# A change to a kernel

A Trainium2 kernel in raw Bass. Each change is traced through the code before it is run; then its result is given, and at the end why.

## The inputs

From the reference program:

~~~python
kernel_name = 'mk_vit_tower_d2_tok_img256_r4_e4b103'
~~~

The reference program's inputs, by name, type and shape:

~~~text
x: float32 [4, 3, 224, 224]
L0_tok_ln1_g: float32 [192]
L0_tok_ln1_b: float32 [192]
L0_tok_W1: float32 [192, 64]
L0_tok_b1: float32 [64]
L0_tok_ln2_g: float32 [64]
L0_tok_ln2_b: float32 [64]
L0_tok_Wp1: float32 [64, 64]
L0_tok_bp1: float32 [64]
L0_tok_lnp_g: float32 [64]
L0_tok_lnp_b: float32 [64]
L0_tok_Wp2: float32 [64, 64]
L0_tok_bp2: float32 [64]
L0_attn_wq: float32 [64, 64]
L0_attn_wk: float32 [64, 64]
L0_attn_wv: float32 [64, 64]
L0_attn_wa: float32 [64, 128]
L0_attn_wg: float32 [64, 64]
L0_attn_wo: float32 [64, 64]
L0_attn_gn_weight: float32 [64]
L0_attn_gn_bias: float32 [64]
L0_attn_bias: float32 [64]
L0_ffn_sW1: float32 [64, 64]
L0_ffn_sb1: float32 [64]
L0_ffn_sW2: float32 [64, 128]
L0_ffn_sb2: float32 [128]
L0_ffn_sW3: float32 [128, 64]
L0_ffn_sb3: float32 [64]
L0_ffn_eW1: float32 [4, 64, 128]
L0_ffn_eb1: float32 [4, 128]
L0_ffn_eW2: float32 [4, 128, 64]
L0_ffn_eb2: float32 [4, 64]
L0_ffn_eW3: float32 [4, 64, 64]
L0_ffn_eb3: float32 [4, 64]
L0_ffn_gW: float32 [64, 4]
L0_ffn_gb: float32 [4]
L1_attn_Q: float32 [8, 32, 64]
L1_attn_K: float32 [8, 32, 64]
L1_attn_VO: float32 [8, 64, 64]
L1_ffn_router_w: float32 [8, 64]
L1_ffn_w1: float32 [8, 64, 64]
L1_ffn_b1: float32 [8, 64]
L1_ffn_w2: float32 [8, 64, 64]
L1_ffn_b2: float32 [8, 64]
~~~

## The kernel

This version passes the check below. Parts that the changes do not touch are left out, as marked.

~~~python
from contextlib import ExitStack
import numpy as np
import concourse.bass as bass
from concourse import mybir
from concourse.alu_op_type import AluOpType as ALU
F32 = mybir.dt.float32
F32R = mybir.dt.float32r
ACT = mybir.ActivationFunctionType
AX = mybir.AxisListType
B, C, IMG, PS = 4, 3, 224, 8
NP = IMG // PS
TOK = NP * NP
HALF = TOK // 2
HCOL = NP // 2
D = 64
# ... lines 16 to 19 left out
T = 112
NT = TOK // T
REST = HALF % T
OROWS = D + REST
HEADS, R = 8, 32
HG = 4
NH = B * HEADS
LEAD = 14
HEAD_HALVES = 2 * NT
RING = 3
# ... lines 30 to 34 left out
HROWS = 98
# ... lines 36 to 48 left out
    before = {t: t.n for t in per}
# ... lines 50 to 77 left out
def build(nc, x, table_a, table_b, out):
    ctx = ExitStack()
    with ctx:
# ... lines 81 to 95 left out
        mT = sb(ctx, "mT", [2 * NT, T], F32R)
# ... lines 97 to 139 left out
        VBs = sb(reg2, "VBs", [128, 4, 2 * D + 2])
        PT = sb(reg2, "PT", [T, NT, TOK])
        CT = sb(reg2, "CT", [128, HALF])
# ... lines 143 to 147 left out
        Ks = sb(reg2, "Ks", [HROWS, 4, TOK], F32R)
# ... lines 149 to 162 left out
        P = ctx.enter_context(nc.psum_tensor("P", [128, 8, 512], F32))
        def bank(n, w=HALF):
            return P[:, n, 0:w]
# ... lines 166 to 177 left out
            return rsm if S == 5 else rs
        TOK2, POOL3, GATE, MOE0, ATT, MOE1 = range(6)
        pixels_in, wa_in, wb_in = sem("pixels_in"), sem("wa_in"), sem("wb_in")
        xf_in = [sem(f"xf_in{b}") for b in range(B)]
        vec_step, act_step = sem("vec_step"), sem("act_step")
        pair_full, pair_done, turned_full, turned_done = sem("pair_full"), sem("pair_done"), sem("turned_full"), sem("turned_done")
        gate_full, gate_used, base_ready = sem("gate_full"), sem("gate_used"), sem("base_ready")
        out_full, out_done = sem("out_full"), sem("out_done")
        w1_full, w1_ready, wp1_full, wp1_ready = sem("w1_full"), sem("w1_ready"), sem("wp1_full"), sem("wp1_ready")
        eps_set, woy_ready, sel0_ready, sel1_ready = sem("eps_set"), sem("woy_ready"), sem("sel0_ready"), sem("sel1_ready")
        stats_ready, sd_ready, xn_ready = sem("stats_ready"), sem("sd_ready"), sem("xn_ready")
        turned, xT_ready, patch_full, t0_done = sem("turned"), sem("xT_ready"), sem("patch_full"), sem("t0_done")
        vo_full, vb_ready = sem("vo_full"), sem("vb_ready")
        bias_in, bias_full, rows0_cleared = sem("bias_in"), sem("bias_full"), sem("rows0_cleared")
        means_set, copied, rstd_full = sem("means_set"), sem("copied"), sem("rstd_full")
        centred, squared, var_full, rstd_ready, normed = (sem("centred"), sem("squared"), sem("var_full"),
                                                          sem("rstd_ready"), sem("normed"))
        main_full, silu_ready, h0_ready = sem("main_full"), sem("silu_ready"), sem("h0_ready")
        h_ready = sem("h_ready")
        rows_cleared, logits_read = sem("rows_cleared"), sem("logits_read")
        logits_out, logits_turned = sem("logits_out"), sem("logits_turned")
        logits_full, expo_in, expo_out, gates_ready = (sem("logits_full"), sem("expo_in"), sem("expo_out"),
                                                       sem("gates_ready"))
        hid_full, hid_done = sem("hid_full"), sem("hid_done")
        wbc_full, wbc_done, moe_full = sem("wbc_full"), sem("wbc_done"), sem("moe_full")
        qk_full, qk_hi, qk_lo = sem("qk_full"), sem("qk_hi"), sem("qk_lo")
        qk_raw, pool_hi, qk_split = sem("qk_raw"), sem("pool_hi"), sem("qk_split")
        xv_full, xv_done, ones_set = sem("xv_full"), sem("xv_done"), sem("ones_set")
        slot_in = [sem(f"slot_in{s}") for s in range(4)]
        value_in = [sem(f"value_in{s}") for s in range(4)]
        mrow_in = [sem(f"mrow_in{s}") for s in range(4)]
        max_full, max_done, mhl_ready = sem("max_full"), sem("max_done"), sem("mhl_ready")
        turn_full, turn_done = sem("turn_full"), sem("turn_done")
        st_full, exp_done, av_done, ctx_done = sem("st_full"), sem("exp_done"), sem("av_done"), sem("ctx_done")
        proj_full, proj_done = sem("proj_full"), sem("proj_done")
        added, summed, join_full = sem("added"), sem("summed"), sem("join_full")
        stored = [sem(f"stored{b}") for b in range(B)]
        block = ctx.enter_context(nc.Block())
        QK_ORDER = ((0, 0), (1, 0), (0, 1), (1, 1))
        FIRST_RING = ((0, 1), (2, 3))
        LATER_RING = ((3, 4), (5, 6))
        XV_BANK = 7
        BETWEEN = {0: (("qk", 1, 0),), 1: (("qk", 1, 1),), 2: (("qk", 1, 2),), 3: (("qk", 1, 3),), 4: (("qk", 2, 0),),
                   5: (("xv", 1), ("qk", 2, 1)), 6: (("qk", 2, 2),), 7: (("qk", 2, 3),), 9: (("qk", 3, 0),),
                   10: (("xv", 2), ("qk", 3, 1)), 11: (("qk", 3, 2),), 12: (("qk", 3, 3),), 13: (("xv", 3),)}
# ... lines 223 to 234 stand in the diff
        NROWS = len(EARLY) * NGT * 2
        OUT_PARTS = ((0, 4), (4, OC))
        ROWS_AT = 2
        def hid_index():
            index, n = {}, 0
            for b in range(B + 1):
                if b >= 1:
                    for p in range(E0 // 2):
                        for h in range(2):
                            index["l2", b - 1, p, h] = n
                            n += 1
                    for h in range(2):
                        index["s2", b - 1, h] = n
                        n += 1
                if b < B:
                    index["s1", b] = n
                    n += 1
                for e in range(E0):
                    if e == ROWS_AT and b >= 1:
                        index["wT", b - 1] = n
                        n += 1
                    if b < B:
                        for h in range(2):
                            index["l1", b, e, h] = n
                            n += 1
            return index
        HID = hid_index()
        WBC_BANKS = (5, 6)
        def hidden_pair(m):
            return 2 * (m % 2) if m < AHEAD else 0
        def gate_pair(m):
            return 0 if m > AHEAD + PAIRS and m % 2 else 2
        def block_bank(b, part):
# ... lines 268 to 276 stand in the diff
                engine.wait_ge(t0_done, GROUPS)
            elif S == POOL3:
                engine.wait_ge(main_full, b + 1)
            elif S == MOE0:
                engine.wait_ge(copied, B * (S - POOL3) + b + 1)
            else:
                engine.wait_ge(centred, 4 * (S - GATE) + b + 1)
        def bias_of(S):
            return biasc[:, S - POOL3:S - POOL3 + 1] if S in (POOL3, GATE) else None
        def squared_by_vector(S):
            return range(B // 2, B) if S == TOK2 else range(0)
        def rows_bank(S, b):
            return bank(4 + b if S == MOE0 else b)
        def var_bank(S):
            return {TOK2: 3, MOE0: 0}.get(S, 4)
        def rstd_bank(S, b):
            return bank(4 + b if S == TOK2 else b) if S != MOE0 else rows_bank(S, b)
        def main_bank(S, b):
            return bank((4 if S == GATE else 0) + (b + 1) % B)
        def round_of(S):
            return S + 1 + (S == MOE1)
        LN, EXP, SILU = "natural_log", "exp_and_others", "silu_and_others"
        rows = out.rearrange("b (k i h j cd) d -> b i k h j (cd d)", k=REP, i=NP, h=2, j=OJ)
        def store(queue, b, j):
            queue.wait_ge(out_done, 2 * b + 2)
            for k in range(REP):
                queue.dma_start(rows[b, :, k, :, j, :], OT[j * NP:(j + 1) * NP, b, :, :]).then_inc(stored[b], 16)
        @block.sync
        def _(sync):
            for b in range(B):
                sync.dma_start(X[b:T:B, :, :, :].rearrange("i c p w -> i c (p w)"),
                               x[b].rearrange("c (i p) w -> i c (p w)", p=PS)).then_inc(pixels_in, 16)
            sync.wait_ge(pixels_in, 16 * B)
            sync.dma_start(wa[:, EARLY_A:WIDTH_A], table_a[:, EARLY_A:WIDTH_A]).then_inc(wb_in, 16)
            sync.dma_start(wb[:, :], table_b).then_inc(wb_in, 16)
            def features_in(b):
                sync.wait_ge(normed, 4 * ATT + b + 1)
                for h in range(2):
                    sync.dma_start(XF[:, b, h * HALF:(h + 1) * HALF],
                                   xhat[h * D:(h + 1) * D, b, :]).then_inc(xf_in[b], 16)
            def fill_stacks(i, s, queries=0, keys=0):
                rows = slice(s * R, (s + 1) * R)
                if queries:
                    sync.wait_ge(qk_lo, queries)
                for dst, src in ((Qs[0:R, s, :], QKH[rows, 0, i, :]), (Qs[R:2 * R, s, :], QKH[rows, 0, i, :]),
# ... lines 322 to 325 left out
                for dst, src in ((Ks[0:R, s, :], QKH[rows, 1, i, :]), (Ks[R:2 * R, s, :], QKL[rows, 1, i, :]),
                                 (Ks[2 * R:3 * R, s, :], QKH[rows, 1, i, :])):
                    sync.dma_start(dst.bitcast(F32), src.bitcast(F32)).then_inc(slot_in[s], 16)
            def fill_values(b, group, s):
                sync.dma_start(XVs[:, s, :], XV[:, b, :, :].rearrange("p t d -> p (t d)")).then_inc(value_in[s], 16)
                sync.dma_start(VBs[:, s, :], VB[:, group * 4 + s, :]).then_inc(value_in[s], 16)
            def rows_to_stack(i, s):
                sync.wait_ge(turn_done, 4 * i + s + 1)
                for r in range(2):
                    sync.dma_start(Qs[96 + r:97 + r, s, :].bitcast(F32), mT[r * NT:(r + 1) * NT, :].bitcast(F32)).then_inc(mrow_in[s], 16)
# ... lines 336 to 349 left out
            def heads(i, b, group):
                for s in range(4):
                    sync.wait_ge(st_full, HEAD_HALVES * (4 * i + s + 1))
                    fill_stacks(i + 1, s)
                    rows_to_stack(i + (s >= 2), (s + 2) % 4)
                    sync.wait_ge(proj_full, 4 * i + s + 1)
# ... lines 356 to 371 left out
        def _(scalar):
# ... lines 373 to 438 left out
            def exponents(n):
# ... lines 440 to 442 left out
                elif n == 1:
# ... lines 444 to 451 left out
            for b in range(B + 1):
# ... lines 453 to 465 left out
                for e in range(E0):
                    if e == ROWS_AT and b >= 1:
                        hidden(("wT", c), wT0[:, :], ACT.Copy, rows=96)
# ... lines 469 to 473 left out
                if b == 2:
                    nc.scalar.preload_act_table_set(LN)
                    scalar.wait_ge(var_full, ATT + 1)
                    rstd(rs[0:R, :], P[0:R, 4, 0:HALF], eps[0:R, :])
            def project_high(n):
                q, g = QK_ORDER[n]
                for h in range(2):
                    scalar.wait_ge(qk_full, 2 * n + h + 1)
                    nc.scalar.activation(QKH[:, q, g, h * HALF:(h + 1) * HALF], bank(FIRST_RING[n % 2][h]), ACT.Copy)\
                      .then_inc(qk_hi, 1)
            def project_raw(b, n):
                q, g = QK_ORDER[n]
                m = RAW.index((b, n))
                for h in range(2):
                    scalar.wait_ge(qk_full, 8 * b + 2 * n + h + 1)
                    nc.scalar.activation(QKL[:, q, 2 * b + g, h * HALF:(h + 1) * HALF].bitcast(F32),
                                         bank(raw_banks(m)[h]), ACT.Copy).then_inc(qk_raw, 1)
            def values_out(b):
                scalar.wait_ge(xv_full, b + 1)
                nc.scalar.activation(XV[:, b, :, 0:D - 1],
                                     P[0:T, XV_BANK, 0:NT * D].rearrange("p (t d) -> p t d", d=D)[:, :, 0:D - 1],
                                     ACT.Copy).then_inc(xv_done, 1)
            nc.scalar.preload_act_table_set(LN)
            for n in range(2):
                project_high(n)
            for b in range(1, B):
                scalar.wait_ge(centred, 4 * (ATT - GATE) + b + 1)
                nc.scalar.activation(sq[:, b, :], bank(3 + b), ACT.Square).then_inc(squared, 1)
            scalar.wait_ge(var_full, ATT + 2)
            rstd(rs[:, :], bank(7), eps[:, :])
            for n in range(2, 4):
                project_raw(0, n)
            values_out(0)
            def max_rows(i, s, place):
                n, at = place
                scalar.wait_ge(turn_full, 4 * i + s + 1)
                nc.scalar.activation(mT[:, :], P[0:2 * NT, n, at:at + T], ACT.Copy).then_inc(turn_done, 1)
            for j in range(LEAD):
                if j == 8:
                    max_rows(0, 0, FIRST_ROWS)
                for kind, *at in BETWEEN.get(j, ()):
                    if kind == "qk":
                        project_raw(*at)
                    else:
                        values_out(*at)
# ... lines 519 to 531 stand in the diff
                nc.scalar.activation(gate1.e21[:, n], gate1.d21[:, n], ACT.Tanh, scale=-0.5).then_inc(expo_out, 1)
# ... lines 533 to 543 stand in the diff
                            nc.scalar.activation(sqm[:, b, :], bank(b), ACT.Square).then_inc(squared, 1)
                        nc.scalar.preload_act_table_set(LN)
                        scalar.wait_ge(var_full, FIRST_ROUND)
                        rstd(rsm[0:LAST * R, :], P[0:LAST * R, 0, 0:HALF], eps[0:LAST * R, :])
                    if final and s == 3:
                        half_distance(0)
                    context_out(n, first and s == 0)
            four_heads(0, first=True)
            repeat(scalar, 1, 7, {}, four_heads)
            four_heads(7, final=True)
            nc.scalar.preload_act_table_set("gelu_and_others")
            def gelu(m):
                scalar.wait_ge(pair_full, m + 1)
                n = hidden_pair(m)
                nc.scalar.activation(g1[:, m // PAIRS, m % PAIRS, :, :], P[:, n:n + 2, 0:HALF], ACT.Gelu,
                                     bias=Bt("mb1")[:, m % PAIRS:m % PAIRS + 1]).then_inc(pair_done, 1)
            for m in range(AHEAD):
                gelu(m)
            nc.scalar.preload_act_table_set(LN)
            scalar.wait_ge(var_full, FIRST_ROUND + 1)
            rstd(rsm[0:R, :], P[0:R, LAST_BANK, 0:HALF], eps[0:R, :])
            nc.scalar.preload_act_table_set("gelu_and_others")
            for m in range(AHEAD, TANH_AT):
                gelu(m)
            def rows_out_of(b, part):
                c0, c1 = OUT_PARTS[part]
                scalar.wait_ge(out_full, 2 * b + part + 1)
                nc.scalar.activation(OT[:, b, :, :].rearrange("p h (c d) -> p h c d", d=D)[:, :, c0:c1, :],
                                     P[0:OJ * NP, block_bank(b, part), 0:(c1 - c0) * 128].rearrange("p (c h d) -> p h c d", h=2, d=D),
                                     ACT.Copy).then_inc(out_done, 1)
            half_distance(1)
            rows_out_of(0, 0)
            gelu(TANH_AT)
            rows_out_of(0, 1)
            for b in range(1, B):
                for part in range(2):
                    rows_out_of(b, part)
            store(scalar, B - 1, 1)
        @block.gpsimd
        def _(pool):
            pool.wait_ge(t0_done, GROUPS)
            nc.gpsimd.memset(gate0.wsp[:, :, :].bitcast(F32), 0.0).then_inc(rows0_cleared, 1)
            for m, (b, n) in enumerate(RAW):
                for q, g in (QK_ORDER[n],):
                    for h in range(2):
# ... lines 589 to 602 left out
            for n in range(NH - 3):
# ... lines 604 to 615 left out
        def _(pe):
            def mm(dst, lhsT, rhs, start=True, stop=True, **more):
                return nc.tensor.matmul(dst, lhsT, rhs, start=start, stop=stop, **more)
# ... lines 619 to 672 left out
            def weights(b):
# ... lines 674 to 678 left out
                elif b == 1:
                    mm(P[:, 2, 0:128], A("wp2_t"), Bt("center"))
                    mm(P[:, 2, 128:256], A("wo_t"), Bt("center")).then_inc(wp1_full, 1)
                elif b == 2:
# ... lines 683 to 685 left out
            def folded(b):
# ... lines 687 to 690 left out
                elif b < B - 1:
# ... lines 692 to 731 left out
            def bank_of(key, first):
                k = HID[key]
                n, size = k % 4, 4
                if k - size >= first:
                    pe.wait_ge(hid_done, k - size + 1)
                elif k < size:
# ... lines 738 to 773 left out
            def project_pair(b, n):
                q, g = QK_ORDER[n]
                for h in range(2):
                    if (b, n) in RAW:
# ... lines 778 to 781 left out
                        elif m < 4:
# ... lines 783 to 816 left out
            for b in range(B):
# ... lines 818 to 824 left out
                elif b >= 1:
# ... lines 826 to 840 left out
                for h in range(2):
                    mm(P[h * D:(h + 1) * D, 7, 0:HALF], A("sw3"), s2[:, h, :], False, False, skip_group_check=True)
                for m in range(2, E0):
                    broadcast_gate(sel0r[:, 1, m - 2, :], wT0[:, :], E0 * b + m)
                if b == B - 1:
                    for n in range(2):
                        project_pair(0, n)
                for m in range(E0):
                    if m == 2 and b + 1 < B:
                        second_layer(b + 1, 0)
                    pe.wait_ge(wbc_done, E0 * b + m + 1)
                    h = m % 2
                    last = mm(P[h * D:(h + 1) * D, 7, 0:HALF], ew3[:, m // 2, :], h2[:, m // 2, h, :], False,
                              m // 2 == E0 // 2 - 1, skip_group_check=True)
                last.then_inc(moe_full, 1)
            centre(2)
            centre(3)
            variances(range(B), 7)
            for n in range(2, 4):
                project_pair(0, n)
            spread_rstd(range(1, B), ATT + 2)
            def turn_values(b):
                pe.wait_ge(xf_in[b], 32)
                if b == 0:
                    pe.wait_ge(ones_set, 1)
                    mm(P[0:OROWS, OUT_BANK, 0:NT * (D + 1)], Bt("mean", T)[:, 0:OROWS],
                       XV[:, 2:4, :, :].rearrange("p b t d -> p (b t d)")[:, 0:NT * (D + 1)])
                else:
                    pe.wait_ge(xv_done, b)
                if b >= 2:
                    pe.wait_ge(turn_done, 1)
                for t in range(NT):
                    last = nc.tensor.transpose(P[0:T, XV_BANK, t * D:(t + 1) * D], XF[:, b, t * T:(t + 1) * T],
                                               Bt("ident", D)[:, 0:D])
                last.then_inc(xv_full, 1)
            def max_half(i, s, t, c, bank_, back):
                half = HEAD_HALVES * (4 * i + s) + 2 * t + c
                if t == 0 and c == 0:
                    pe.wait_ge(slot_in[s], 96 * (i + 1))
                if back is not None:
                    pe.wait_ge(max_done, half - back + 1)
                mm(P[0:T, bank_, 0:HALF], Qs[0:96, s, t * T:(t + 1) * T], Ks[0:96, s, c * HALF:(c + 1) * HALF]).then_inc(max_full, 1)
            def max_turn(i, s, place):
                n, at = place
                pe.wait_ge(mhl_ready, 4 * i + s + 1)
# ... lines 886 to 907 stand in the diff
                last.then_inc(av_done, 1)
            def head_out(i, s, first, half):
                n, W = 4 * i + s, D + 1
                if half == 0:
                    pe.wait_ge(ctx_done, n + 1)
                    if not first:
                        pe.wait_ge(proj_done, n)
                    for k in range(2):
# ... lines 916 to 924 stand in the diff
                    pe.wait_ge(added, HEADS * (b + 1))
                else:
                    pe.wait_ge(summed, 1)
                for k in range(HALF // T):
                    for h in range(2):
                        mm(P[h * D:(h + 1) * D, n, k * T:(k + 1) * T], OUT[0:T, b, (2 * k + h) * D:(2 * k + h + 1) * D],
                           Bt("ident", T)[:, 0:T])
                for h in range(2):
                    own = slice(h * D, h * D + REST)
                    last = mm(P[h * D:(h + 1) * D, n, HALF - REST:HALF], OUT[own, b, (NT - 1) * D:NT * D], Bt("ident")[own, own])
                last.then_inc(join_full, 1)
            def centre_rows(b, n):
                pe.wait_ge(h_ready, 2 * B + b + 1)
                mm(bank(n), Bt("center"), H[:, b, :]).then_inc(centred, 1)
            def row_variances(images, n):
                for b in images:
                    pe.wait_ge(squared, B * MOE1 + b + 1)
                    pe.wait_ge(copied, B * (MOE1 - POOL3) + b + 1)
                    at = 0 if b == LAST else b * R
                    last = mm(P[at:at + R, n, 0:HALF], means[:, :], sqm[:, b, :])
                last.then_inc(var_full, 1)
            def spread_rows(images, n):
                pe.wait_ge(rstd_ready, FIRST_ROUND + (LAST in images))
                for b in images:
                    rows = slice(0, R) if b == LAST else slice(b * R, (b + 1) * R)
                    mm(bank(n + b % B if b != LAST else n), spread[rows, :], rsm[rows, :]).then_inc(rstd_full, 1)
            def router(images, n):
                for b in images:
                    pe.wait_ge(normed, 4 * MOE1 + b + 1)
                    at = 0 if b == LAST else b * R
                    last = mm(P[at:at + R, n, 0:HALF], Bt("router"), xhat[:, b, :])
                last.then_inc(logits_full, 1)
            def turn_router(images, n):
                rows = len(images) * R
                pe.wait_ge(logits_out, 2 + (LAST in images))
                for ct in range(NGT):
                    last = nc.tensor.transpose(P[0:GT, n, ct * rows:(ct + 1) * rows], gate1.lt[0:rows, ct * GT:(ct + 1) * GT],
                                               Bt("ident", rows)[:, 0:rows])
                last.then_inc(logits_turned, 1)
            def four_heads(i, first=False, final=False):
                for s in range(4):
                    ahead, more = (i + (s >= 2), (s + 2) % 4), not (final and s >= 2)
                    for u in range(NT):
                        if final and s == 2 and u in (0, 2, 4):
                            join(u // 2, u // 2)
                        if final and s == 3:
                            if u == 0:
                                spread_rows(EARLY, 0)
                            elif u == 2:
# ... lines 974 to 996 stand in the diff
            pe.wait_ge(qk_raw, 4)
            for j in range(LEAD):
                if j == 8:
                    pe.wait_ge(xv_done, 2)
                    max_turn(0, 0, FIRST_ROWS)
                for c in range(2):
                    max_half(0, j // 7, j % 7, c, (2 * j + c + 1) % RING, RING if j > 1 or (j, c) == (1, 1) else None)
                for kind, *at in BETWEEN.get(j, ()):
                    if kind == "qk":
                        project_pair(*at)
                    else:
                        turn_values(*at)
            pe.wait_ge(xv_done, B)
            pe.wait_ge(qk_raw, 2 * len(RAW))
            four_heads(0, first=True)
            repeat(pe, 1, 7, {}, four_heads)
            four_heads(7, final=True)
            mw1 = Bt("mw1").rearrange("p (e n) -> p e n", e=PAIRS)
            mw2 = Bt("mw2").rearrange("p (e n) -> p e n", e=PAIRS)
            def hidden_layer(m):
                if m == 0:
                    pe.wait_ge(logits_read, 1)
                if m == 1:
                    pe.wait_ge(exp_done, HEAD_HALVES * NH)
                if m >= 2:
                    pe.wait_ge(pair_done, m - 1 if m < AHEAD else m)
                if m == B * PAIRS - PAIRS:
                    pe.wait_ge(normed, 4 * MOE1 + B)
                for h in range(2):
                    rows = slice(h * D, (h + 1) * D)
                    last = mm(bank(hidden_pair(m) + h), mw1[rows, m % PAIRS, :], xhat[rows, m // PAIRS, :])
                last.then_inc(pair_full, 1)
            def rows_of_image(b):
                for ct in range(NGT):
                    last = nc.tensor.transpose(P[0:96, ROWS_BANKS[b], ct * GT:(ct + 1) * GT],
                                               gate1.wsp[:, rows_of_gates(ct, b), :].bitcast(F32), Bt("ident", GT)[:, 0:GT])
                last.then_inc(turned_full, 1)
            def gate_of(m):
                if m == 0:
                    pe.wait_ge(pair_done, AHEAD)
                elif m == AHEAD + PAIRS + 1:
                    pe.wait_ge(pair_done, B * PAIRS)
                elif m > AHEAD + PAIRS + 1:
                    pe.wait_ge(gate_used, m - 1)
                else:
                    pe.wait_ge(gate_used, m)
                if m % PAIRS == 0:
                    pe.wait_ge(turned_done, m // PAIRS + 1)
                for h in range(2):
                    last = mm(bank(gate_pair(m) + h), sel1r[:, m % PAIRS, h, :], wT1[:, m // PAIRS, :])
                last.then_inc(gate_full, 1)
            def turn_out(b, part):
                pe.wait_ge(h_ready, 3 * B + b + 1)
                if b or part:
                    pe.wait_ge(out_done, 2 * b + part if (b, part) != (LAST, 1) else 2 * b)
                c0, c1 = OUT_PARTS[part]
                for c in range(c0, c1):
                    w = OJ * NP
                    last = nc.tensor.transpose(P[0:w, block_bank(b, part), (c - c0) * 128:(c - c0 + 1) * 128], Y[:, b, c * w:(c + 1) * w],
                                               Bt("ident"))
                last.then_inc(out_full, 1)
# ... lines 1058 to 1063 stand in the diff
            rows_of_image(0)
            pe.wait_ge(ctx_done, NH)
            rows_of_image(1)
            join(LAST, LAST_BANK)
            pe.wait_ge(turned_done, 1)
            rows_of_image(2)
            hidden_layer(2)
            centre_rows(LAST, LAST_BANK)
            hidden_layer(3)
            hidden_layer(4)
            row_variances((LAST,), LAST_BANK)
            hidden_layer(5)
            gate_of(0)
# ... lines 1077 to 1083 stand in the diff
                    mm(bank(sums), mb2r[:, part, :], wT1[:, b, :], part == 0, False, skip_group_check=True)
                for p in range(PAIRS):
                    m = PAIRS * b + p
                    if m + 1 < B * PAIRS:
                        gate_of(m + 1)
                    if AHEAD + m < B * PAIRS:
                        hidden_layer(AHEAD + m)
                    if m == 2:
                        spread_rows((LAST,), LAST_BANK)
                    elif m == 4:
                        router((LAST,), LAST_BANK)
                    elif m == 6:
                        turn_router((LAST,), LAST_BANK)
                    elif m == 10:
                        pe.wait_ge(gates_ready, 3)
                        rows_of_image(LAST)
                    if m in (8, 9):
                        turn_out(0, m - 8)
                    elif m in (10, 11):
                        turn_out(1, m - 10)
                    elif m in (14, 15):
                        turn_out(2, m - 14)
                    pe.wait_ge(gate_used, m + 1)
                    for h in range(2):
                        last = mm(P[h * D:(h + 1) * D, sums, 0:HALF], mw2[:, p, :], g1[:, b, p, h, :], False,
                                  p == PAIRS - 1, skip_group_check=True)
                last.then_inc(moe_full, 1)
            for part in range(2):
                turn_out(B - 1, part)
        @block.vector
        def _(vector):
            steps = Tally()
            def own():
                vector.wait_ge(vec_step, steps.now())
            nc.vector.memset(eps[:, :], EPS).then_inc(eps_set, 1)
            nc.vector.memset(VB[:, :, :], 0.0).then_inc(vec_step, steps.one())
            nc.vector.memset(means[:, :], 0.0).then_inc(vec_step, steps.one())
            nc.vector.memset(XV[:, :, :, :], 1.0)
            nc.vector.memset(Ks[96:98, :, :].bitcast(F32), 1.0).then_inc(ones_set, 1)
            def pixels(g, q):
                return X.rearrange("p c r w -> p (c r) w")[:, :, bass.ds((q // 2 * HCOL + 2 * g + q % 2) * PS, PS)]
            def stats(g, p):
                for q in range(4):
                    nc.vector.bn_stats(bst[:, p, q, :], pixels(g, q)).then_inc(vec_step, steps.one())
            def moments(g, p):
# ... lines 1129 to 1288 left out
            for b in range(B):
# ... lines 1290 to 1297 left out
                    vector.wait_ge(copied, B * (ATT - POOL3) + 1)
                    nc.vector.tensor_tensor(sq[:, 0, :], xhat[:, 0, :], xhat[:, 0, :], ALU.mult).then_inc(squared, 1)
                elif b == 1:
                    vector.wait_ge(rstd_full, B * ATT + 1)
                    nc.vector.tensor_tensor(xhat[:, 0, :], xhat[:, 0, :], bank(4), ALU.mult).then_inc(normed, 1)
            for n, (q, g) in enumerate(QK_ORDER[0:2]):
                for h in range(2):
                    cols = (slice(None), q, g, slice(h * HALF, (h + 1) * HALF))
                    vector.wait_ge(qk_hi, 2 * n + h + 1)
                    nc.vector.tensor_tensor(QKL[cols], bank(FIRST_RING[n][h]), QKH[cols].bitcast(F32), ALU.subtract)\
                      .then_inc(qk_lo, 1)
            for b in range(1, B):
                vector.wait_ge(squared, B * ATT + b + 1)
                nc.vector.tensor_copy(xhat[:, b, :], bank(3 + b)).then_inc(copied, 1)
            for b in range(1, B):
                vector.wait_ge(rstd_full, B * ATT + b + 1)
                nc.vector.tensor_tensor(xhat[:, b, :], xhat[:, b, :], bank(3 + b), ALU.mult).then_inc(normed, 1)
            def row_max(i, s, t, c, n):
                vector.wait_ge(max_full, HEAD_HALVES * (4 * i + s) + 2 * t + c + 1)
                nc.vector.tensor_reduce(mx[:, s % 2, c, t:t + 1], bank(n)[0:T, :], AX.X, ALU.max)\
                  .then_inc(max_done, 1)
            def minus_max(i, s, turns):
                vector.wait_ge(max_done, 14 * (4 * i + s) + 14)
                nc.vector.tensor_tensor(mxf[:, :], mx[:, s % 2, 0, :], mx[:, s % 2, 1, :], ALU.max).then_inc(vec_step, steps.one())
                own()
                if not (isinstance(turns, int) and turns == 0):
                    vector.wait_ge(turn_full, turns)
                nc.vector.tensor_scalar(mhl[:, 0:NT], mxf[:, :], -1.0, None, ALU.mult).then_inc(vec_step, steps.one())
                own()
                nc.vector.scalar_tensor_tensor(mhl[:, NT:2 * NT], mxf[:, :], -1.0, mhl[:, 0:NT].bitcast(F32),
                                               ALU.mult, ALU.subtract).then_inc(mhl_ready, 1)
            def divide(i, s, first=False):
                got = P[0:OROWS, OUT_BANK, 0:NT * (D + 1)].rearrange("p (t d) -> p t d", d=D + 1)
                vector.wait_ge(proj_full, 4 * i + s + 1)
                nc.vector.reciprocal(zi[:, :], got[:, :, D]).then_inc(vec_step, steps.one())
                own()
                if s == 3:
                    vector.wait_ge(added, 4 * i + 1)
                elif s == 0 and not first:
                    vector.wait_ge(added, 4 * i)
                nc.vector.tensor_tensor(part[:, s % 3, :].rearrange("p (t d) -> p t d", d=D), got[:, :, 0:D],
                                        zi[:, :].unsqueeze(2).broadcast_to([OROWS, NT, D]), ALU.mult).then_inc(proj_done, 1)
            def four_heads(i, first=False, final=False):
                for s in range(4):
                    ahead, more = (i + (s >= 2), (s + 2) % 4), not (final and s >= 2)
# ... lines 1343 to 1349 stand in the diff
                        for b in EARLY:
                            join_rows(b, b)
                    if final and s == 3:
                        for b in EARLY:
                            normalised(b, b)
                        copy_router(EARLY, 0)
                    if not (first and s == 0):
                        divide(i if s else i - 1, (s - 1) % 4, first)
                    if final and s == 2:
                        for b in EARLY:
                            centred_rows(b, b)
            def operands():
                nc.vector.tensor_copy(sel1r[:, :, :, :], Bt("sel1", 96).rearrange("p (e h n) -> p e h n", e=PAIRS, h=2))\
                  .then_inc(sel1_ready, 1)
                split_weights(mb2r[:, 0, :], mb2r[:, 1, :], Bt("mb2", 96)).then_inc(sel1_ready, 1)
            def join_rows(b, n):
                vector.wait_ge(join_full, b + 1)
                nc.vector.tensor_tensor(H[:, b, :], bank(n), H[:, b, :], ALU.add).then_inc(h_ready, 1)
            def centred_rows(b, n):
                if b in EARLY:
                    vector.wait_ge(squared, B * MOE1 + b + 1)
                else:
                    vector.wait_ge(centred, 4 * (MOE1 - GATE) + b + 1)
                nc.vector.tensor_copy(xhat[:, b, :], bank(n)).then_inc(copied, 1)
                if b == LAST:
                    vector.wait_ge(copied, B * (MOE1 - POOL3) + b + 1)
                    nc.vector.tensor_tensor(sqm[:, b, :], xhat[:, b, :], xhat[:, b, :], ALU.mult).then_inc(squared, 1)
            def normalised(b, n):
                vector.wait_ge(copied, B * (MOE1 - POOL3) + b + 1)
                vector.wait_ge(rstd_full, B * MOE1 + b + 1)
                nc.vector.tensor_tensor(xhat[:, b, :], xhat[:, b, :], bank(n), ALU.mult).then_inc(normed, 1)
            def copy_router(images, n):
                rows = len(images) * R
                vector.wait_ge(logits_full, 2 + (LAST in images))
                nc.vector.tensor_copy(gate1.lt[0:rows, :], P[0:rows, n, 0:HALF]).then_inc(logits_out, 1)
            for j in range(LEAD):
                if j == 7:
                    minus_max(0, 0, 0)
                for c in range(2):
                    row_max(0, j // 7, j % 7, c, (2 * j + c + 1) % RING)
            minus_max(0, 1, 1)
            four_heads(0, first=True)
            repeat(vector, 1, 7, {steps: 4 * 3}, four_heads)
            four_heads(7, final=True)
            def route(images, bank_, stage):
# ... lines 1395 to 1437 left out
            def rows_in(b):
                vector.wait_ge(turned_full, b + 1)
                nc.vector.tensor_copy(wT1[:, b, :], P[0:96, ROWS_BANKS[b], 0:HALF]).then_inc(turned_done, 1)
# ... lines 1441 to 1443 left out
            vector.wait_ge(proj_done, NH)
            vector.wait_ge(added, NH - 1)
# ... lines 1446 to 1448 left out
            join_rows(LAST, LAST_BANK)
            rows_in(2)
            centred_rows(LAST, LAST_BANK)
# ... lines 1452 to 1458 left out
            for m in range(B * PAIRS):
# ... lines 1460 to 1465 left out
                if m == 3:
                    normalised(LAST, LAST_BANK)
                elif m == 5:
                    copy_router((LAST,), LAST_BANK)
                elif m in (7, 8, 9):
                    route((LAST,), LAST_BANK, m - 7)
                elif m == 10:
# ... lines 1473 to 1570 left out
~~~

## The check

Each version is built for the chip and then run in the instruction-level simulator with its race detector on. The run must end, and the outputs must be finite and agree with the reference within bounds. A version can fail by a data race, a semaphore race, a deadlock, NaN or inf, wrong values, a read of memory that it has not written, or a refusal by the build. The simulator fills memory that was never written with NaN and refuses most reads of bytes that still belong to an earlier tile. The race detector takes semaphore waits and drains, with what follows from them, as order. Queue order serves between TensorE's matmuls and transposes, except in the row-tile case below; on another engine it does not order a compute instruction's write after an earlier compute instruction's read, whatever the distance. It also counts as data races, when nothing orders them, two engines on one PSUM bank and 32-partition quadrant, reads included; two matmuls from different row tiles of one tiling mode into one bank and quadrant; and two Pool instructions in which different Q7 cores both read or both write the same 16 partitions, the cores being counted from each operand's start partition. A wait on an engine's compute instruction covers its earlier compute instructions. Most reads of SBUF or PSUM bytes last written under another tensor's name are refused, padding included.

## Change 1, to the kernel above

~~~diff
--- before.py
+++ after.py
@@ -223,12 +223,14 @@
         RAW = [(b, n) for b in range(B) for n in range(4) if b or n >= 2]
         def raw_banks(m):
             return FIRST_RING[m] if m < 2 else LATER_RING[m % 2]
-        SCORE_BANK, CTX_BANK, OUT_BANK = 3, 6, 7
-        MAX_ROWS, FIRST_ROWS = (CTX_BANK, HALF), (XV_BANK, 0)
-        TURN_AT, OUT_AT = 1, (3, 5)
+        MAX_BANKS, SCORE_BANK, OUT_BANK = (0, 1, 2, 6), 3, 7
+        CTX_AT = 2
+        CTX_BANK = SCORE_BANK + CTX_AT
+        MAX_ROWS, FIRST_ROWS = (MAX_BANKS[3], 0), (XV_BANK, 0)
+        OUT_AT = (3, 5)
         EARLY, LAST = range(B - 1), B - 1
         FIRST_ROUND = MOE1 + 2
-        LAST_BANK, ROWS_BANKS = 4, (5, 6, 5, 4)
+        LAST_BANK, ROWS_BANKS = 4, (6, 5, 6, 4)
         MOE1_BANKS = (7, 6)
         AHEAD = 6
         TANH_AT = 15
@@ -268,9 +270,13 @@
             return LAST_BANK if (b, part) == (LAST, 1) else 5
         def rows_of_gates(ct, b):
             return ct * len(EARLY) + b if b in EARLY else NGT * len(EARLY) + ct
-        def half_in_loop(s, u, c):
-            return HEAD_HALVES * s + 2 * u + c
-        def last_in_bank(j):
+        def max_bank(j):
+            return MAX_BANKS[j % len(MAX_BANKS)]
+        def last_max(j):
+            return 2 if j < 2 else 5 if j < 4 else 4
+        def score_bank(j):
+            return SCORE_BANK + j % RING
+        def last_score(j):
             return 2 if j < 2 else RING
         def wait_centred(engine, S, b):
             if S == TOK2:
@@ -519,13 +525,13 @@
             def exp_half(n, s, u, c):
                 scalar.wait_ge(st_full, HEAD_HALVES * n + 2 * u + c + 1)
                 nc.scalar.activation(PT[:, u, c * HALF:(c + 1) * HALF],
-                                     P[0:T, SCORE_BANK + half_in_loop(s, u, c) % RING, 0:HALF],
+                                     P[0:T, score_bank(2 * u + c), 0:HALF],
                                      ACT.Exp, scale=float(D) ** -0.5).then_inc(exp_done, 1)
             def context_out(n, first):
                 scalar.wait_ge(av_done, 7 * n + 7)
                 if not first:
                     scalar.wait_ge(proj_full, n)
-                nc.scalar.activation(CT[:, :], bank(6), ACT.Copy).then_inc(ctx_done, 1)
+                nc.scalar.activation(CT[:, :], bank(CTX_BANK), ACT.Copy).then_inc(ctx_done, 1)
             def half_distance(k):
                 n = slice(0, NROWS) if k == 0 else slice(NROWS, None)
                 scalar.wait_ge(expo_in, 4 + k)
@@ -533,11 +539,12 @@
             def four_heads(i, first=False, final=False):
                 for s in range(4):
                     n = 4 * i + s
+                    if not (final and s == 3):
+                        scalar.wait_ge(mrow_in[s], 32 * (i + 1))
+                        max_rows(i + (s == 3), (s + 1) % 4, MAX_ROWS)
                     for u in range(NT):
                         for c in range(2):
                             exp_half(n, s, u, c)
-                        if u == TURN_AT and not (final and s == 3):
-                            max_rows(i + (s == 3), (s + 1) % 4, MAX_ROWS)
                     if final and s == 2:
                         for b in EARLY:
                             scalar.wait_ge(centred, 4 * (MOE1 - GATE) + b + 1)
@@ -886,22 +893,22 @@
                 nc.tensor.transpose(P[0:2 * NT, n, at:at + T], mhl[:, :].bitcast(F32), Bt("ident", T)[:, 0:T]).then_inc(turn_full, 1)
             def score_half(i, s, u, c, first):
                 k = HEAD_HALVES * (4 * i + s) + 2 * u + c
-                j = half_in_loop(s, u, c)
+                j = 2 * u + c
                 if u == 0 and c == 0:
                     pe.wait_ge(mrow_in[s], 32 * (i + 1))
-                if not (first and j < RING):
-                    pe.wait_ge(exp_done, k - last_in_bank(j) + 1)
-                mm(P[0:T, SCORE_BANK + j % RING, 0:HALF], Ks[:, s, u * T:(u + 1) * T],
+                if j == CTX_AT and not (first and s == 0):
+                    pe.wait_ge(ctx_done, 4 * i + s)
+                elif not (first and s == 0 and j < RING):
+                    pe.wait_ge(exp_done, k - last_score(j) + 1)
+                mm(P[0:T, score_bank(j), 0:HALF], Ks[:, s, u * T:(u + 1) * T],
                    Qs[:, s, c * HALF:(c + 1) * HALF]).then_inc(st_full, 1)
-            def context_tile(i, s, u, first):
+            def context_tile(i, s, u):
                 n = 4 * i + s
                 if u == 0:
                     pe.wait_ge(value_in[s], 32 * (i + 1))
-                    if not first:
-                        pe.wait_ge(ctx_done, n)
-                    if not (isinstance(n, int) and n == NH - 1):
-                        pe.wait_ge(turn_done, n + 2)
-                pe.wait_ge(exp_done, HEAD_HALVES * n + 2 * u + 2)
+                    pe.wait_ge(exp_done, HEAD_HALVES * (n + 1) - RING + 1)
+                elif 2 * u + 2 > HEAD_HALVES - RING + 1:
+                    pe.wait_ge(exp_done, HEAD_HALVES * n + 2 * u + 2)
                 for h in range(2):
                     last = mm(P[h * D:(h + 1) * D, CTX_BANK, 0:HALF], XVs[:, s, u * D:(u + 1) * D], PT[:, u, h * HALF:(h + 1) * HALF],
                               u == 0, u == NT - 1, skip_group_check=True)
@@ -916,9 +923,11 @@
                         mm(P[0:T, OUT_BANK, 2 * k * W:2 * (k + 1) * W], CT[:, k * T:(k + 1) * T], VBs[:, s, :])
                 else:
                     mm(P[0:T, OUT_BANK, 4 * W:6 * W], CT[:, 2 * T:3 * T], VBs[:, s, :])
-                    for h in range(2):
-                        last = mm(P[h * D:h * D + REST, OUT_BANK, 6 * W:7 * W], CT[:, 3 * T:HALF], VBs[:, s, h * W:(h + 1) * W])
-                    last.then_inc(proj_full, 1)
+            def head_rest(s):
+                W = D + 1
+                for h in range(2):
+                    last = mm(P[h * D:h * D + REST, OUT_BANK, 6 * W:7 * W], CT[:, 3 * T:HALF], VBs[:, s, h * W:(h + 1) * W])
+                last.then_inc(proj_full, 1)
             def join(b, n):
                 if b in EARLY:
                     pe.wait_ge(max_done, HEAD_HALVES * NH)
@@ -974,23 +983,24 @@
                                 router(EARLY, 0)
                             elif u == 4:
                                 turn_router(EARLY, 1)
-                        if u == TURN_AT and not (final and s == 3):
-                            if not (first and s == 0):
-                                pe.wait_ge(ctx_done, 4 * i + s)
-                            pe.wait_ge(turn_done, 4 * i + s + 1)
+                        if u == 0 and not (final and s == 3):
                             max_turn(i + (s == 3), (s + 1) % 4, MAX_ROWS)
                         if u in OUT_AT and not (first and s == 0):
                             head_out(i if s else i - 1, (s - 1) % 4, first and s == 1, OUT_AT.index(u))
                         for c in range(2):
-                            j = half_in_loop(s, u, c)
+                            j = 2 * u + c
                             if more:
-                                max_half(*ahead, u, c, j % RING, last_in_bank(j))
+                                if j == 3:
+                                    pe.wait_ge(turn_done, 4 * i + s + 2)
+                                max_half(*ahead, u, c, max_bank(j), last_max(j))
                             score_half(i, s, u, c, first)
                     if final and s == 2:
                         for b in EARLY:
                             centre_rows(b, b)
+                    if not (first and s == 0):
+                        head_rest((s - 1) % 4)
                     for u in range(NT):
-                        context_tile(i, s, u, first and s == 0)
+                        context_tile(i, s, u)
                         if final and s == 2 and u == 2:
                             row_variances(EARLY, 0)
             turn_values(0)
@@ -1058,6 +1068,7 @@
             hidden_layer(0)
             for half in range(2):
                 head_out(7, 3, False, half)
+            head_rest(3)
             hidden_layer(1)
             pe.wait_ge(gates_ready, 2)
             pe.wait_ge(sel1_ready, 2)
@@ -1077,7 +1088,7 @@
             for b in range(B):
                 sums = MOE1_BANKS[b % 2]
                 if b == 1:
-                    pe.wait_ge(turned_done, 2)
+                    pe.wait_ge(turned_done, 3)
                 if b >= 2:
                     pe.wait_ge(h_ready, 3 * B + b - 1)
                 for part in range(2):
@@ -1343,7 +1354,7 @@
                     if more:
                         for u in range(NT):
                             for c in range(2):
-                                row_max(*ahead, u, c, half_in_loop(s, u, c) % RING)
+                                row_max(*ahead, u, c, max_bank(2 * u + c))
                         minus_max(*ahead, 4 * i + s + 2)
                     if final and s == 2:
                         operands()
~~~

### Trace

1. The hunks in order.
   - Constants: max halves take banks 0, 1, 2, 6; scores keep 3, 4, 5; the context moves from bank 6 to 5; MAX_ROWS becomes (6, 0); ROWS_BANKS becomes (6, 5, 6, 4).
   - Index helpers: `max_bank`, `last_max`, `score_bank` and `last_score` replace the running ring.
   - Scalar: exponent banks, the context bank, and `max_rows` moved ahead of the exponents behind a new `mrow_in` wait.
   - PE: waits of `score_half` and `context_tile`; `head_rest` split from `head_out`; `max_turn` at u == 0 without its two waits; a `turn_done` wait at j == 3.
   - PE tail: `head_rest(3)`, and `turned_done` raised from 2 to 3.
   - Vector: `row_max` reads `max_bank`.

2. Max banks. A head has j = 0..13: banks 0, 1, 2, 6, 0, ..., with j = 11 on 6, 12 on 0 and 13 on 1. Reuse distances to the previous head: j=0 to 12 is 2, j=1 to 13 is 2, j=2 to 10 is 6, j=3 to 11 is 6, then 4. `return 2 if j < 2 else 5 if j < 4 else 4` waits for the same or a later read. Is the start different, since the lead uses bank (h+1)%3? Lead half 25 is in bank 2, 26 in 0, 27 in 1. Head 2 has halves 28, 29, 30, waiting for 26, 27, 25. Those are exactly the last readers, so the 5 is sufficient there. The vector reads `max_bank(2 * u + c)`, the same mapping.

3. Bank 6 is shared by max halves and the row turn. In iteration n, PE turns head n+1 at u == 0. Could vector still be reading j=11 of head n+1? `max_turn` waits `mhl_ready` n+2, and `minus_max` of that head first waits all 14 of its `max_done`. Closed. Then j=3 of head n+2 writes bank 6 while scalar may read the turn: `pe.wait_ge(turn_done, 4 * i + s + 2)` is n+2, the count that `max_rows` of head n+1 reaches. Closed. At iteration 0, bank 6 last held a raw projection, closed by `pe.wait_ge(qk_raw, 2 * len(RAW))`.

4. Removed waits at the old turn. The `ctx_done` wait guarded bank 6 when it held the context, which it no longer does. The `turn_done` n+1 wait guarded the previous turn in bank 6; the previous iteration's j=3 waited that same count. For the heads with `more` false (final, s=2), the last turn is head 31 and the previous one was waited at s=1. First-row bank 7: `turn_done` 2 at iteration 0 covers scalar's first read before `head_out` in iteration 1.

5. Does `max_rows` overwrite mT while DMA still reads it? Formerly the exponents before it implied `mrow_in`. Now `scalar.wait_ge(mrow_in[s], 32 * (i + 1))` stands in front: two DMAs of 16 for head n. The next increments on that slot need `turn_done` of head n+4, so no other increment meets the wait. The sequence holds for n = 0, 8 and 30.

6. Scores. Banks by j: 3, 4, 5, repeating; j=11 is on 5, 12 on 3, 13 on 4. At j=0 and 1, distance 2 names previous j=12 and 13. At j=2 the earlier user of bank 5 is the context of head n-1, and `pe.wait_ge(ctx_done, 4 * i + s)` is n, scalar's copy of that context. Otherwise distance 3. The first head's first three have no wait, covered by `qk_raw`.

7. Context in bank 5. At u=0 the wait is 14(n+1)-2 = 14n+12, so exponents 0..11 are done, j=11 in bank 5 among them. Tiles u=0..5 need halves up to 11: same count. For u=6, 14 > 12 and the wait is 14n+14. Exponents 12 and 13 read banks 3 and 4. No other matmul enters bank 5 during accumulation, so no `first_mm` clears its bits; the two column halves are in different quadrants, which the Trainium skill's PSUM page gives as independent zero regions. PT of head n is overwritten only after `context_out` waited `av_done` 7n+7.

8. `head_rest` after the scores. It reads CT and VBs slot (s-1)%4 and raises `proj_full`. CT is overwritten by `context_out(n)`, which waits `proj_full` n, raised before the context tiles of head n: no overwrite and no cycle. Vector's `divide` still waits `proj_full`, and the next `head_out` waits `proj_done`. VBs refill follows the printed sync wait on `proj_full`; its remaining lines are left out.

9. Is there a slot deadlock? Sync's `rows_to_stack` of head n+2 waits `turn_done` n+3, from scalar's start of iteration n+1; that needs `mrow_in` of head n+1, issued one sync iteration earlier, and `turn_full` n+3, which needs max halves of iteration n. Sync then waits `proj_full` n+1, raised after scores of iteration n+1, whose rows were issued in sync iteration n-1. Everything points backwards.

10. Final heads. At s=2 PE issues joins and centres on banks 0..2, then `head_rest`, then tiles with variances at u=2. Vector goes `join_rows`, `divide` (released by `head_rest`), `centred_rows`; `row_variances` waits `copied` after that. Scalar's squares come after its exponents and wait only `centred`. At s=3, spread, router and turn precede `head_rest`; vector normalises and copies logits before `divide`, then routes, which releases `half_distance(0)`. No cycle.

11. Tail. `rows_of_image(0)` writes bank 6 before the explicit `ctx_done`: the last reader was `max_rows` of head 31, ordered because head 31's scores waited `mrow_in[3]`, whose DMA waited `turn_done` 32. Image 1 in bank 5 follows `pe.wait_ge(ctx_done, NH)`. Image 2 in bank 6 follows `turned_done` 1. MOE sums for b=1 enter bank 6 after `turned_done` 3, image 2's copy. `turn_out` in bank 5 follows `h_ready`, later on vector than `rows_in(1)`.

12. Values are unchanged in formula: each half is written and read in matching banks. Dynamic indices use the same linear forms already in waits. The riskiest access is the j=3 max half into bank 6, closed by `turn_done` n+2 together with `mhl_ready` before the turn. No fault was found; the forecast is a pass, with the left-out sync lines as the remaining doubt.

Verdict before the run: it passes the check (chance of passing: 86 in 100).

### Result

The version passed the check. It also gave the right result on a Trainium2 chip.

## Why change 1 passed

A near version failed with a data race:

~~~text
RaceCondition: Single-core race (core 0)
WRITE(mT) without proper synchronization with prior op READ(mT) that updates mrow_in0 to 16, but this WRITE only waited on mrow_in0 >= 0. The prior op is SDMA packets on HWDGE queue of SP (qSPDynamicHW) engines 0,1,2,3,4,5,6 (#40 on engine 0).
Prior Instruction I-102 :  SP DMACopy wait:S[turn_done]>=1 out=[dt.float32@Qs_set+301056:[[3136, 1], [112, 7], [1, 112]]] in=[dt.float32@mT_set:[[112, 7], [1, 1], [1, 112]]] queue=qSPDynamicHW mode=Copy oob_is_err=True cce_op=AluOpType.bypass single_packet=False ant_dge_precooked=False  update:S[mrow_in0]+=16
[cut]
~~~

From that version to this one:

~~~diff
--- before.py
+++ after.py
@@ -541,4 +541,5 @@
                     n = 4 * i + s
                     if not (final and s == 3):
+                        scalar.wait_ge(mrow_in[s], 32 * (i + 1))
                         max_rows(i + (s == 3), (s + 1) % 4, MAX_ROWS)
                     for u in range(NT):
@@ -907,5 +908,6 @@
                     pe.wait_ge(value_in[s], 32 * (i + 1))
                     pe.wait_ge(exp_done, HEAD_HALVES * (n + 1) - RING + 1)
-                pe.wait_ge(exp_done, HEAD_HALVES * n + 2 * u + 2)
+                elif 2 * u + 2 > HEAD_HALVES - RING + 1:
+                    pe.wait_ge(exp_done, HEAD_HALVES * n + 2 * u + 2)
                 for h in range(2):
                     last = mm(P[h * D:(h + 1) * D, CTX_BANK, 0:HALF], XVs[:, s, u * D:(u + 1) * D], PT[:, u, h * HALF:(h + 1) * HALF],
~~~

The change moves `max_rows` from after the exponents of `u == TURN_AT` to the front of each head on Scalar. `max_rows` rewrites the single tile `mT` for the next head, while Sync's `rows_to_stack` DMAs of the current head read it into `Qs`.

In the old place the order came for nothing extra. Scalar first ran `exp_half`, which waits `st_full`; PE's first score of a head waits `mrow_in[s]` at `32 * (i + 1)`. So both DMAs had ended before `mT` was written again.

At the front of the head no exponent stands between. The added `scalar.wait_ge(mrow_in[s], 32 * (i + 1))` restores the order: two DMAs of 16 per head on that slot, so the wait covers both.

The near version lacks that line. Its message names WRITE(mT) against READ(mT) by I-102, the Sync DMA that waits `turn_done` >= 1 and raises `mrow_in0` to 16; the write "only waited on mrow_in0 >= 0". That is the first head's row DMA, and the writer is likely Scalar's `max_rows` for the second head. The rule is the message's: a write must be ordered after a DMA's earlier read. The other differing lines, in `context_tile`, only skip waits: 14n+12 already covers u = 0 to 5.

The trace in hindsight. The deciding step is 5: it asks whether `max_rows` overwrites `mT` under the DMA, sees that the exponents used to imply `mrow_in`, and closes it with 32 for each head. The near message shows that hazard.

Step 2 holds: inside the loop j = 2 and j = 3 wait for the read 5 halves back, which is later than the read 6 halves back that they need. 

Step 8 left the slot refill to unprinted Sync lines; the simulator pass settles that doubt for the checker.

To carry over. When an overwrite of a single tile is moved ahead of work on its engine, check whether that work's waits were what ordered it after a DMA's read of the tile, and look for an explicit wait on that DMA's full count.
